# Extra TensorE work in the row-maximum transpose stage (`mrow`) of the second attention's groups

A Trainium2 kernel in raw Bass, reviewed for correctness before it was run.

## The reference

~~~python
import numpy as np
import jax
import jax.numpy as jnp
def _softmax(x, axis=-1):
    return jax.nn.softmax(x, axis=axis)
def _gelu(x):
    return jax.nn.gelu(x, approximate=True)
def _silu(x):
    return jax.nn.silu(x)
def _sigmoid(x):
    return jax.nn.sigmoid(x)
def _layernorm(x, axis=-1, eps=1e-05):
    m = jnp.mean(x, axis=axis, keepdims=True)
    v = jnp.var(x, axis=axis, keepdims=True)
    return (x - m) / jnp.sqrt(v + eps)
def _scatter_add(tgt, idx, src, axis=0):
    return tgt.at[idx].add(src)
def _segment_sum(src, seg, n):
    return jax.ops.segment_sum(src, seg, n)
kernel_name = 'mk_hybrid_d1_jaxref_r8_6499fb'
def setup_inputs(seed: int=0):
    np.random.seed(seed)
    _w = jnp.asarray
    def _L0_attn_a_setup():
        import jax, jax.numpy as jnp
        import numpy as np
        import math
        D_MODEL = 128
        N_HEADS = 16
        HEAD_DIM = D_MODEL // N_HEADS
        ROT_DIM = min(32, D_MODEL // 4)
        def _xavier(key, fan_in, fan_out):
            lim = math.sqrt(6.0 / (fan_in + fan_out))
            return jax.random.uniform(key, (fan_in, fan_out), jnp.float32, -lim, lim)
        key = jax.random.key(seed)
        ks = jax.random.split(key, 6)
        x = jax.random.normal(ks[0], (2, 256, D_MODEL), jnp.float32)
        Wq = _xavier(ks[1], D_MODEL, D_MODEL)
        Wk = _xavier(ks[2], D_MODEL, D_MODEL)
        Wv = _xavier(ks[3], D_MODEL, D_MODEL)
        Wr = _xavier(ks[4], D_MODEL, N_HEADS * ROT_DIM)
        Wo = _xavier(ks[5], D_MODEL, D_MODEL)
        z = jnp.zeros((D_MODEL,), jnp.float32)
        zr = jnp.zeros((N_HEADS * ROT_DIM,), jnp.float32)
        return {'x': x, 'Wq': Wq, 'bq': z, 'Wk': Wk, 'bk': z, 'Wv': Wv, 'bv': z, 'Wr': Wr, 'br': zr, 'Wo': Wo, 'bo': z}
    _L0_attn_a_in = _L0_attn_a_setup()
    def _L0_attn_b_setup():
        import jax, jax.numpy as jnp
        import numpy as np
        NUM_HEADS = 16
        DEPTH = 0
        def rotate_half(x):
            x1, x2 = jnp.split(x, 2, axis=-1)
            return jnp.concatenate((-x2, x1), axis=-1)
        def rotary_tables(seq_len, rot_dim, dtype):
            inv_freq = 1.0 / 10000.0 ** (jnp.arange(0, rot_dim, 2, dtype=jnp.float32) / rot_dim)
            freqs = jnp.arange(seq_len, dtype=jnp.float32)[:, None] * inv_freq[None, :]
            emb = jnp.concatenate((freqs, freqs), axis=-1)
            return (emb.astype(dtype), jnp.cos(emb).astype(dtype), jnp.sin(emb).astype(dtype))
        key = jax.random.key(seed)
        ks = jax.random.split(key, 7)
        B, N, C = (1, 256, 128)
        hd = C // NUM_HEADS
        std_qkv = (1.0 / C) ** 0.5
        std_proj = (1.0 / (2 * C)) ** 0.5
        return {'x': jax.random.normal(ks[0], (B, N, C), dtype=jnp.float32), 'W_qkv': jax.random.normal(ks[1], (6 * C, C), dtype=jnp.float32) * std_qkv, 'W_proj': jax.random.normal(ks[2], (C, 2 * C), dtype=jnp.float32) * std_proj, 'lambda_q1': jax.random.normal(ks[3], (hd,), dtype=jnp.float32) * 0.1, 'lambda_q2': jax.random.normal(ks[4], (hd,), dtype=jnp.float32) * 0.1, 'lambda_k1': jax.random.normal(ks[5], (hd,), dtype=jnp.float32) * 0.1, 'lambda_k2': jax.random.normal(ks[6], (hd,), dtype=jnp.float32) * 0.1}
    _L0_attn_b_in = _L0_attn_b_setup()
    def _L0_ffn_setup():
        import jax, jax.numpy as jnp
        import numpy as np
        D_MODEL = 128
        D_HIDDEN = 512
        NUM_EXPERTS = 8
        B, T = (2, 256)
        key = jax.random.key(seed)
        ks = jax.random.split(key, 8)
        s = 0.02
        x = jax.random.normal(ks[0], (B, T, D_MODEL), dtype=jnp.float32)
        Wg = jax.random.normal(ks[1], (D_MODEL, NUM_EXPERTS), dtype=jnp.float32) * s
        bg = jnp.zeros((NUM_EXPERTS,), dtype=jnp.float32)
        W1 = jax.random.normal(ks[2], (NUM_EXPERTS, D_MODEL, D_HIDDEN), dtype=jnp.float32) * s
        b1 = jnp.zeros((NUM_EXPERTS, D_HIDDEN), dtype=jnp.float32)
        W2 = jax.random.normal(ks[3], (NUM_EXPERTS, D_HIDDEN, D_MODEL), dtype=jnp.float32) * s
        b2 = jnp.zeros((NUM_EXPERTS, D_MODEL), dtype=jnp.float32)
        return {'x': x, 'Wg': Wg, 'bg': bg, 'W1': W1, 'b1': b1, 'W2': W2, 'b2': b2}
    _L0_ffn_in = _L0_ffn_setup()
    _d = {'L0_attn_a_x': _L0_attn_a_in['x'], 'L0_attn_a_Wq': _L0_attn_a_in['Wq'], 'L0_attn_a_bq': _L0_attn_a_in['bq'], 'L0_attn_a_Wk': _L0_attn_a_in['Wk'], 'L0_attn_a_bk': _L0_attn_a_in['bk'], 'L0_attn_a_Wv': _L0_attn_a_in['Wv'], 'L0_attn_a_bv': _L0_attn_a_in['bv'], 'L0_attn_a_Wr': _L0_attn_a_in['Wr'], 'L0_attn_a_br': _L0_attn_a_in['br'], 'L0_attn_a_Wo': _L0_attn_a_in['Wo'], 'L0_attn_a_bo': _L0_attn_a_in['bo'], 'L0_attn_b_W_qkv': _L0_attn_b_in['W_qkv'], 'L0_attn_b_W_proj': _L0_attn_b_in['W_proj'], 'L0_attn_b_lambda_q1': _L0_attn_b_in['lambda_q1'], 'L0_attn_b_lambda_q2': _L0_attn_b_in['lambda_q2'], 'L0_attn_b_lambda_k1': _L0_attn_b_in['lambda_k1'], 'L0_attn_b_lambda_k2': _L0_attn_b_in['lambda_k2'], 'L0_ffn_Wg': _L0_ffn_in['Wg'], 'L0_ffn_bg': _L0_ffn_in['bg'], 'L0_ffn_W1': _L0_ffn_in['W1'], 'L0_ffn_b1': _L0_ffn_in['b1'], 'L0_ffn_W2': _L0_ffn_in['W2'], 'L0_ffn_b2': _L0_ffn_in['b2']}
    _x0 = _d['L0_attn_a_x']
    _d['L0_attn_a_x'] = jax.random.normal(jax.random.fold_in(jax.random.key(seed), 1), (8, 512, 128), dtype=_x0.dtype)
    del _x0
    return _d
def reference(L0_attn_a_x, L0_attn_a_Wq, L0_attn_a_bq, L0_attn_a_Wk, L0_attn_a_bk, L0_attn_a_Wv, L0_attn_a_bv, L0_attn_a_Wr, L0_attn_a_br, L0_attn_a_Wo, L0_attn_a_bo, L0_attn_b_W_qkv, L0_attn_b_W_proj, L0_attn_b_lambda_q1, L0_attn_b_lambda_q2, L0_attn_b_lambda_k1, L0_attn_b_lambda_k2, L0_ffn_Wg, L0_ffn_bg, L0_ffn_W1, L0_ffn_b1, L0_ffn_W2, L0_ffn_b2):
    def _L0_attn_a_ref(x, Wq, bq, Wk, bk, Wv, bv, Wr, br, Wo, bo):
        import jax, jax.numpy as jnp
        import numpy as np
        import math
        D_MODEL = 128
        N_HEADS = 16
        HEAD_DIM = D_MODEL // N_HEADS
        ROT_DIM = min(32, D_MODEL // 4)
        def _xavier(key, fan_in, fan_out):
            lim = math.sqrt(6.0 / (fan_in + fan_out))
            return jax.random.uniform(key, (fan_in, fan_out), jnp.float32, -lim, lim)
        B, S, _ = x.shape
        H, Dh, Dr = (N_HEADS, HEAD_DIM, ROT_DIM)
        q = (x @ Wq + bq).reshape(B, S, H, Dh)
        k = (x @ Wk + bk).reshape(B, S, H, Dh)
        v = (x @ Wv + bv).reshape(B, S, H, Dh)
        r = (x @ Wr + br).reshape(B, S, H, Dr)
        q = jnp.concatenate([q, r], axis=-1)
        k = jnp.concatenate([k, r], axis=-1)
        scale = 1.0 / math.sqrt(Dh + Dr)
        scores = jnp.einsum('bqhd,bkhd->bhqk', q * scale, k)
        attn = jax.nn.softmax(scores, axis=-1)
        out = jnp.einsum('bhqk,bkhd->bqhd', attn, v).reshape(B, S, H * Dh)
        return out @ Wo + bo
    def _L0_attn_b_ref(x, W_qkv, W_proj, lambda_q1, lambda_q2, lambda_k1, lambda_k2):
        import jax, jax.numpy as jnp
        import numpy as np
        NUM_HEADS = 16
        DEPTH = 0
        def rotate_half(x):
            x1, x2 = jnp.split(x, 2, axis=-1)
            return jnp.concatenate((-x2, x1), axis=-1)
        def rotary_tables(seq_len, rot_dim, dtype):
            inv_freq = 1.0 / 10000.0 ** (jnp.arange(0, rot_dim, 2, dtype=jnp.float32) / rot_dim)
            freqs = jnp.arange(seq_len, dtype=jnp.float32)[:, None] * inv_freq[None, :]
            emb = jnp.concatenate((freqs, freqs), axis=-1)
            return (emb.astype(dtype), jnp.cos(emb).astype(dtype), jnp.sin(emb).astype(dtype))
        B, N, C = x.shape
        H = NUM_HEADS
        hd = C // H
        scale = hd ** (-0.5)
        lambda_init = 0.8 - 0.6 * np.exp(-0.3 * DEPTH)
        qkv = jnp.einsum('bnc,dc->bnd', x, W_qkv)
        qkv = qkv.reshape(B, N, 6, H, hd).transpose(2, 0, 3, 1, 4)
        q = jnp.concatenate((qkv[0], qkv[1]), axis=-1)
        k = jnp.concatenate((qkv[2], qkv[3]), axis=-1)
        v = jnp.concatenate((qkv[4], qkv[5]), axis=-1)
        _, cos, sin = rotary_tables(N, 2 * hd, x.dtype)
        q = q * cos + rotate_half(q) * sin
        k = k * cos + rotate_half(k) * sin
        q1, q2 = jnp.split(q, 2, axis=-1)
        k1, k2 = jnp.split(k, 2, axis=-1)
        attn1 = jnp.einsum('bhid,bhjd->bhij', q1, k1) * scale
        attn2 = jnp.einsum('bhid,bhjd->bhij', q2, k2) * scale
        lam1 = jnp.exp(jnp.sum(lambda_q1 * lambda_k1))
        lam2 = jnp.exp(jnp.sum(lambda_q2 * lambda_k2))
        lam = (lam1 - lam2 + lambda_init).astype(x.dtype)
        probs = jax.nn.softmax(attn1, axis=-1) - lam * jax.nn.softmax(attn2, axis=-1)
        out = jnp.einsum('bhij,bhjd->bhid', probs, v)
        out = out.transpose(0, 2, 1, 3).reshape(B, N, 2 * C)
        out = jnp.einsum('bnd,cd->bnc', out, W_proj)
        return out
    def _L0_ffn_ref(x, Wg, bg, W1, b1, W2, b2):
        import jax, jax.numpy as jnp
        import numpy as np
        D_MODEL = 128
        D_HIDDEN = 512
        NUM_EXPERTS = 8
        B, T = (2, 256)
        gate_logits = jnp.einsum('btd,de->bte', x, Wg) + bg
        gate_scores = jax.nn.softmax(gate_logits, axis=-1)
        top1_idx = jnp.argmax(gate_scores, axis=-1)
        top1_mask = jax.nn.one_hot(top1_idx, NUM_EXPERTS, dtype=x.dtype)
        top1_weight = jnp.sum(gate_scores * top1_mask, axis=-1, keepdims=True)
        h = jax.nn.silu(jnp.einsum('btd,edh->bteh', x, W1) + b1)
        o = jnp.einsum('bteh,ehd->bted', h, W2) + b2
        y = jnp.sum(o * top1_mask[..., None], axis=2) * top1_weight
        return y
    x = L0_attn_a_x
    x = x + _L0_attn_a_ref(_layernorm(x, axis=-1), L0_attn_a_Wq, L0_attn_a_bq, L0_attn_a_Wk, L0_attn_a_bk, L0_attn_a_Wv, L0_attn_a_bv, L0_attn_a_Wr, L0_attn_a_br, L0_attn_a_Wo, L0_attn_a_bo)
    x = x + _L0_ffn_ref(_layernorm(x, axis=-1), L0_ffn_Wg, L0_ffn_bg, L0_ffn_W1, L0_ffn_b1, L0_ffn_W2, L0_ffn_b2)
    x = x + _L0_attn_b_ref(_layernorm(x, axis=-1), L0_attn_b_W_qkv, L0_attn_b_W_proj, L0_attn_b_lambda_q1, L0_attn_b_lambda_q2, L0_attn_b_lambda_k1, L0_attn_b_lambda_k2)
    x = x + _L0_ffn_ref(_layernorm(x, axis=-1), L0_ffn_Wg, L0_ffn_bg, L0_ffn_W1, L0_ffn_b1, L0_ffn_W2, L0_ffn_b2)
    return x
_drawn_inputs = setup_inputs
def setup_inputs(seed=0):
    import zlib
    import numpy as np
    out = dict(_drawn_inputs(seed))
    spreads = {'L0_attn_a_bq': (0.0, 0.8),
     'L0_attn_a_bk': (0.0, 0.8),
     'L0_attn_a_bv': (0.0, 0.1),
     'L0_attn_a_br': (0.0, 0.8),
     'L0_attn_a_bo': (0.0, 0.1),
     'L0_ffn_bg': (0.0, 0.391),
     'L0_ffn_b1': (0.0, 0.8),
     'L0_ffn_b2': (0.0, 0.1)}
    factors = {'L0_attn_b_lambda_q1': 8.0,
     'L0_attn_b_lambda_q2': 8.0,
     'L0_attn_b_lambda_k1': 8.0,
     'L0_attn_b_lambda_k2': 5.279,
     'L0_ffn_W1': 3.296,
     'L0_ffn_W2': 3.007}
    for name, (base, spread) in spreads.items():
        noise = np.random.default_rng([zlib.crc32(name.encode()), seed]).standard_normal(out[name].shape)
        drawn = base * np.exp(spread * noise) if base else spread * noise
        out[name] = jnp.asarray(drawn.astype(out[name].dtype))
    for name, factor in factors.items():
        out[name] = (out[name] * factor).astype(out[name].dtype)
    return out
~~~

## The kernel before

This version passed the check below.

Parts that the change does not touch are left out, as marked.

~~~python
from contextlib import ExitStack
import numpy as np
import concourse.bass as bass
from concourse import mybir
F32 = mybir.dt.float32
F16 = mybir.dt.float16
BF16 = mybir.dt.bfloat16
I32 = mybir.dt.int32
U32 = mybir.dt.uint32
ALU = mybir.AluOpType
ACT = mybir.ActivationFunctionType
AX = mybir.AxisListType.X
B = 8
S = 512
D = 128
T = B * S
NE = 8
FH = 512
FT = 4 * 7 + NE - 1
REG = 7 * S + 128
ROWW = 259
EPS = 1e-5
WEW = FH + 4 * D + D
BIAS = {"bv": (0, 128), "bo": (128, 128), "bg": (256, 8)}
BIASW = 3
NA, NBT = 6, 4
HLN = 8
DIRECT = 4
DIRECTS = 16 * 12
NB = 2 * B
NG = 4 * B + 8 * B
SCALE_A = float(1.0 / np.sqrt(40.0))
SCALE_B = float(8 ** -0.5)
SEGS = [(0, 3), (3, 8), (8, 14), (14, 16)]
NS = len(SEGS)
BLOCKS = [(k, t) for k, (lo, hi) in enumerate(SEGS) for t in range(4 * (hi - lo) + NE - 1)]
TAIL = [m for m, (k, t) in enumerate(BLOCKS) if k == NS - 1]
NM = len(BLOCKS)
M0 = TAIL[0]
OB = 0
RB = [1, 2, 3, 4, 5, 6, 7]
MOST = {"lead": 5, "score": 3, "smax": 3, "other": 3}
# ... lines 43 to 86 left out
AT_COUNT = [b + 1 if b < B else B + 2 * (b - B) + 2 for b in range(NB)]
GD = 17
RTN = 20
# ... lines 90 to 112 left out
STAGES = {
# ... lines 114 to 131 left out
TURN = 0.067
HOP = {"tensor": 0.189, "vector": 0.117, "scalar": 0.126, "gpsimd": 0.135, "sync": 0.045}
LANDS = {"direct": 2.5, "xload": 4.0, "setup": 3.0, "put": 5.5, "stack": 3.2, "mput": 2.0, "weights": 5.0, "rows": 4.2, "blank": 6.0, "weights_b": 4.0,
         "weights_p": 3.0, "wload": 14.0, "wstore": 8.0, "scatter": 4.0, "fill": 5.0, "send": 4.0}
FROM = [(19.77, 0.35), (33.0, 0.5), (82.0, 0.5), (100.00, 0.10)]
SHIFT = {"b_lo": -0.1, "columns": -0.35, "fhi": 0.5, "glogit": 0.5, "gplace": -0.25, "mix": 0.25, "mrow": -0.1, "ocopy": -0.25, "pv": 0.5,
         "rows": 0.5, "silu_t": 0.5, "smax": 0.35, "vproj": -0.25, "weigh": -0.35, "weights": -0.15, "wsum": -0.1, "xload": -0.25}
WEIGHT = {"tensor": 0.12, "vector": 0.0, "scalar": 0.02, "gpsimd": 0.0, "sync": 0.0}
# ... lines 140 to 145 left out
MAIN = ("smax", "rowmax", "score", "expo", "pv")
ENGINES = ("tensor", "vector", "scalar", "gpsimd", "sync")
def schedule(ticks=False):
# ... lines 149 to 570 left out
    LAST = [None]
    jobs = []
    last_of = {}
    def step(job, t):
        while True:
            ask = next(job, None)
            if ask is None:
# ... lines 578 to 669 left out
FIRST = {"split": 1, "feat": 1, "fhi": 1, "stack": DIRECT, "put": NA, "raw": NA * B, "xload": 4}
def build(nc, a):
    with ExitStack() as ctx:
        def sb(name, shape, dt):
            return ctx.enter_context(nc.sbuf_tensor(name, shape, dt))
        ps = ctx.enter_context(nc.psum_tensor("ps", [128, 8, 512], F32))
        ROW = sb("ROW", [128, 16, ROWW], F32)
        STK = sb("STK", [128, 16384], F16)
        V = sb("V", [128, 3, 4, 528], F32)
        P = sb("P", [128, 3, 4, 512], F32)
        BS = sb("BS", [128, BIASW * 128], BF16)
        OR = sb("OR", [128, 512], F32)
        AT = sb("AT", [128, 4, 256], F32)
        ATT = sb("ATT", [128, 2, 512], F32)
        HT = sb("HT", [128, 2, 512], F32)
        HL = sb("HL", [128, HLN, 2, 512], F16)
        RT = sb("RT", [128, 2, 2, 512], F32)
        OT = sb("OT", [128, 256], F32)
        FB = sb("FB", [128, NA + 18], F32)
        one = sb("one", [128, 2, 512], F16)
        WA = sb("WA", [128, 1024], F32)
        WG = sb("WG", [128, NE], F32)
        CS = sb("CS", [128, 2, 512], F32)
        idf = sb("idf", [128, 128], F32)
        ones = sb("ones", [128, 128], BF16)
        ones3 = sb("ones3", [128, 128], BF16)
        tri = sb("tri", [128, 128], BF16)
# ... lines 697 to 709 left out
        G = sb("G", [128, 3, 32], F32)
        g4 = sb("g4", [128, 5, 4], F32)
        OH = sb("OH", [128, 4, NE], F32)
        OHb = sb("OHb", [128, 4, NE], BF16)
        OFF = sb("OFF", [128, 2, 2, NE], F32)
# ... lines 715 to 725 left out
        X = sb("X", [128, 6, ROWW], F32)
        XT = sb("XT", [128, 4, 128], F32)
        WE = sb("WE", [128, 7, WEW], F32)
        Z = sb("Z", [128, 3, 512], F32)
        mean = sb("mean", [128, 128], F32)
        TH = sb("TH", [128, 3, 512], F32)
        xs = [nc.dram_tensor(f"xs{i}", [NE * REG + 128, ROWW], F32, kind="Internal").ap() for i in range(NS)]
        x2 = nc.dram_tensor("x2", [T, D], F32, kind="Internal").ap()
        qka = [nc.dram_tensor(f"qka{i}", [4, 960, 512], F16, kind="Internal").ap() for i in range(2)]
        qkb = [nc.dram_tensor(f"qkb{i}", [8, 128, 2, 512], F16, kind="Internal").ap() for i in range(2)]
        wx = nc.dram_tensor("wx", [NE * 128, WEW], F32, kind="Internal").ap()
        bsd = nc.dram_tensor("bsd", [3, BIASW * 128], BF16, kind="Internal").ap()
# ... lines 738 to 740 left out
        def sem(name):
            if name not in sems:
                sems[name] = ctx.enter_context(nc.semaphore(name))
# ... lines 744 to 751 left out
        SA = STK[:, :].rearrange("p (g w j n) -> p g w j n", g=4, w=2, j=4)
        SG = STK[:, 0:4096].rearrange("p (g w n) -> p g w n", g=4, w=2)
        LW = P[:, 0, :, :].rearrange("p j n -> p (j n)")[:, 0:960]
        LH = P[:, 1, :, :].bitcast(F16)
# ... lines 756 to 805 left out
        def _(eng):
# ... lines 807 to 823 left out
            def put(n):
                i, done = n % HLN, sem(f"pw{n % HLN}")
                hi, lo = HL[:, i, 0, :], HL[:, i, 1, :]
                if n < NA * B:
# ... lines 828 to 837 left out
                    else:
                        high = HL[:, i, 0:1, :].broadcast_to([128, 2, 512])
                        eng.dma_start(to[x - 2, 0:256, :].rearrange("(o r) n -> r o n", o=2), high).then_inc(done, 16)
                        eng.dma_start(to[x - 2, 480:864, :].rearrange("(o r) n -> r o n", o=3)[:, 0:3:2, :], high).then_inc(done, 16)
                        low = HL[:, i, 1:2, :].broadcast_to([128, 2, 512])
                        eng.dma_start(to[x - 2, 256:960, :].rearrange("(o r) n -> r o n", o=2)[0:128], low).then_inc(done, 16)
                    return
# ... lines 845 to 854 left out
            def stack(g):
                b, sl, gl = batch_of(g), g % 4, g - first_of(batch_of(g))
                on.wait_ge("st", scored_all[g - 4])
                for n in needs(g):
                    on.wait_ge(f"pw{n % HLN}", put_count(n))
                if b < B:
                    for w in range(2):
                        eng.dma_start(SA[0:120, sl, w].rearrange("p j n -> p (j n)"),
                                      qka[b % 2][gl, 480 * w:480 * w + 480, :].rearrange("(p j) n -> p (j n)", j=4)).then_inc(
                            sem(f"tp{sl}"), 16)
                else:
                    on.wait_ge("row24", 32)
                    eng.dma_start(SG[:, sl], qkb[b % 2][gl]).then_inc(sem(f"tp{sl}"), 16)
            def weights(m):
                k, t = BLOCKS[m]
                done = sem(f"ldw{weight_slot(m)}")
                w_ = block_place(m)[0]
                if k == NS - 1 and t < 5:
                    on.wait_ge("st", scored_all[4 * B - 1])
                on.wait_ge("wst0", 16)
                on.wait_ge("wst", 16 * (NE - 1))
                if weight_before(m) is not None:
                    on.wait_ge("fo", weight_before(m) + 1)
                if k == NS - 1 and t < NE:
                    eng.dma_start(w_, wx[128 * t:128 * t + 128, :]).then_inc(done, 16)
                    return
                on.wait_ge("rt", RTN * k + 18)
                at = FT + (t - NE if k == NS - 1 else t)
                v = eng.value_load(ri[0:1, k % 2, at:at + 1], min_val=0, max_val=(NE - 1) * 128)
                eng.dma_start(w_, wx[bass.ds(v, 128), :]).then_inc(done, 16)
            def wload(e):
                if e >= 2:
                    on.wait_ge("mix", 2 * (e - 2) + 2)
                if e >= 7:
                    on.wait_ge("wst0", 16)
                eng.dma_start(WE[:, e % 7, :], a["we"][128 * e:128 * e + 128, :]).then_inc(sem(f"wl{e % 2}"), 16)
                eng.dma_start(TH[:, e % 2, :], a["b1"][e].rearrange("(a n) -> a n", a=1).broadcast_to([128, FH])).then_inc(
                    sem(f"wl{e % 2}"), 16)
            def wstore(e):
                on.wait_ge("mix", 2 * e + 2)
                eng.dma_start(wx[128 * e:128 * e + 128, :], WE[:, e % 7, :]).then_inc(sem("wst" if e else "wst0"), 16)
            def rows(m):
                k, t = BLOCKS[m]
                x_ = block_place(m)[1]
                done, _ = x_sem(m)
                for b in range(max(SEGS[k][0], SEGS[k][1] - 4), SEGS[k][1]):
                    on.wait_ge(f"scat{b % 4}", 64 * (b // 4 + 1))
                if k == NS - 1:
                    on.wait_ge("st", scored_all[NG - 1])
                    on.wait_ge("blank", 16 * NE)
                    if t < NE:
                        eng.dma_start(x_, xs[k][REG * t:REG * t + 128, :]).then_inc(sem(done), 16)
                        return
                    on.wait_ge(*sent_sem(m - NE))
                else:
                    on.wait_ge("fill", 16 * NE * (k + 1))
                    if m >= 6:
                        on.wait_ge(*sent_sem(m - 6))
                on.wait_ge("pad", 16 * NS)
                on.wait_ge("rt", RTN * k + 20)
                at = t - NE if k == NS - 1 else t
                v = eng.value_load(ri[0:1, k % 2, at:at + 1], min_val=0, max_val=NE * REG)
                eng.dma_start(x_, xs[k][bass.ds(v, 128), :]).then_inc(sem(done), 16)
            def fill(k):
                on.wait_ge("rt", RTN * k + 2)
                for i in range(NE):
                    v = eng.value_load(ri[0:1, k % 2, 2 * FT + i:2 * FT + i + 1], min_val=i * REG, max_val=i * REG + 7 * S)
                    eng.dma_start(xs[k][bass.ds(v, 128), :], pad[:, :]).then_inc(sem("fill"), 16)
            def blank(i):
                k = NS - 1
                n = 4 * (SEGS[k][1] - SEGS[k][0])
                eng.dma_start(xs[k][i * REG:i * REG + 128 * n, :].rearrange("(t p) c -> p t c", p=128),
                              pad[:, :].rearrange("p (o c) -> p o c", o=1).broadcast_to([128, n, ROWW])).then_inc(sem("blank"), 16)
            def weights_b():
                on.wait_ge("pr", NA * B - 1)
                eng.dma_start(WA[:, 0:768], a["Wqkv"]).then_inc(sem("ld_wb"), 16)
            def weights_p():
                on.wait_ge("vp", B)
                on.wait_ge("op", B)
                eng.dma_start(WA[:, 768:1024].rearrange("p (c n) -> p c n", c=2), a["Wproj"]).then_inc(sem("ld_wp"), 16)
            def setup(i):
                if i in (0, 4, 5):
                    b = {0: 1, 4: 2, 5: 3}[i]
                    eng.dma_start(ROW[:, 4 * b:4 * b + 4, 128:256], x_v[:, 4 * b:4 * b + 4, :]).then_inc(sem(f"ld_x{b}"), 16)
                elif i == 1:
                    on.wait_ge("one", 2)
                    for sl in range(4):
                        eng.dma_start(SA[120:121, sl, 1].rearrange("p j n -> p (j n)"), one[0:4, 1, :]).then_inc(sem("row120"), 16)
                elif i == 2:
                    on.wait_ge("bs", 5)
                    eng.dma_start(bsd.rearrange("r (p c) -> p r c", p=128), bsp[:, :, :]).then_inc(sem("bsd"), 16)
                elif i == 3:
                    on.wait_ge("bsd", 16)
                    on.wait_ge("bz", 3)
                    eng.dma_start(BS[0:3, :], bsd).then_inc(sem("bsd"), 16)
                elif i == 6:
                    eng.dma_start(WG[:, :], a["Wg"]).then_inc(sem("ld_c"), 16)
                    eng.dma_start(CS[:, :, :], a["cs"]).then_inc(sem("ld_c"), 16)
                    eng.dma_start(c8[:, :], a["c8"]).then_inc(sem("ld_c"), 16)
                    eng.dma_start(e4[:, :], a["e4"]).then_inc(sem("ld_c"), 16)
                    eng.dma_start(tio[:, :], a["tio"]).then_inc(sem("ld_c"), 16)
                elif i == 7:
                    on.wait_ge("bz", 3)
                    for j in range(NS):
                        eng.dma_start(xs[j][NE * REG:NE * REG + 128, :], pad[:, :]).then_inc(sem("pad"), 16)
                elif i == 8:
                    for j, n in enumerate(("lq1", "lk1", "lq2", "lk2")):
                        eng.dma_start(lam[:, j, :], a[n].rearrange("(a n) -> a n", a=1).broadcast_to([128, 8])).then_inc(sem("ld_lam"), 16)
                else:
                    for j in range(2):
                        eng.dma_start(qkb[j].rearrange("g (j k) w n -> (g j) k (w n)", k=32)[:, 24:32, :],
                                      one[0:32, :, :].rearrange("p (o w) n -> p o (w n)", o=1).broadcast_to([32, 8, 1024])).then_inc(sem("row24"), 16)
            eng.dma_start(ROW[:, 0:4, 128:256], x_v[:, 0:4, :]).then_inc(sem("ld_x0"), 16)
            eng.dma_start(WA[:, 256:768], a["Wr"]).then_inc(sem("ld_wa"), 16)
            eng.dma_start(FB[:, :], a["fb"]).then_inc(sem("ld_wa"), 16)
            stages = dict(setup=setup, wload=wload, wstore=wstore, xload=xload, put=put, stack=stack, direct=direct, weights=weights, rows=rows, fill=fill, blank=blank, weights_b=weights_b,
                          weights_p=weights_p)
            for stage, index in order["sync"]:
                stages[stage](*index)
        @block.tensor
        def _(eng):
            on = On(eng)
            def bank_for(stage, *index):
                bank, free = bank_of(stage, *index)
                for name, value in free:
                    on.wait_ge(name, value)
                return bank
            def hturn(b):
                on.wait_ge("ap0", 4 * (b + 1))
                on.wait_ge("cst", 5)
                bank = bank_for("hturn", b)
                for i in range(4):
                    mm = eng.transpose(ps[:, bank, 128 * i:128 * i + 128], ROW[:, 4 * (b % 4) + i, 0:128], idf[:, :])
                mm.then_inc(sem("ht"), 1)
            def lead(i):
                bank = bank_for("lead", i)
                on.wait_ge("ld_wa", 112)
                on.wait_ge("htc", 1)
                eng.matmul(ps[0:120, bank, :], LW[:, 120 * i:120 * i + 120], HT[:, 0, :], start=True, stop=True).then_inc(sem("lp"), 1)
            def feat(n):
                bank = bank_for("feat", n)
                if n < NA * B:
                    b, x = n // NA, first_column(n)
                    on.wait_ge("ld_wa", 112)
                else:
                    b, x = B + (n - NA * B) // NBT, (n - NA * B) % NBT
                    on.wait_ge("ld_wb", 16)
                on.wait_ge("htc", b + 1)
                eng.matmul(ps[:, bank, :], WA[:, 128 * x:128 * x + 128], HT[:, b % 2, :], start=True, stop=True).then_inc(sem("pr"), 1)
            def vproj(b, c):
                bank = bank_for("vproj", b, c)
                on.wait_ge("htc", b + 1)
                if b < B:
                    on.wait_ge("bsd", 32)
                    o, n = BIAS["bv"]
                    eng.matmul(ps[:, bank, :], ones3[:, :], BS[:, o:o + n].rearrange("p (o n) -> p o n", o=1).broadcast_to([128, 4, 128]),
                               start=True, stop=False, skip_group_check=True)
                    for i in range(4):
                        mm = eng.matmul(ps[:, bank, 128 * i:128 * i + 128], HT[:, b % 2, 128 * i:128 * i + 128], WA[:, 768:896],
                                        start=False, stop=(i == 3), skip_group_check=True)
                else:
                    for i in range(2):
                        t = 2 * c + i
                        mm = eng.matmul(ps[:, bank, 256 * i:256 * i + 256], HT[:, b % 2, 128 * t:128 * t + 128], WA[:, 512:768],
                                        start=True, stop=True)
                mm.then_inc(sem("vp"), 1)
            def smax(g, c):
                sl, qt = g % 4, c // 4
                bank = bank_for("smax", g, c)
                if g == 0:
                    on.wait_ge("ll", 2 * (c % 4 + len(ring["smax", (g, c)])))
                elif c == 0:
                    on.wait_ge(f"tp{sl}", tp_count(g))
                for i in range(len(ring["smax", (g, c)])):
                    j = c % 4 + i
                    if g < 4 * B:
                        l_, r_ = SA[0:120, sl, 0, j, 128 * qt:128 * qt + 128], SA[0:120, sl, 1, j, :]
                    else:
                        l_, r_ = SG[32 * j:32 * j + 32, sl, 0, 128 * qt:128 * qt + 128], SG[32 * j:32 * j + 32, sl, 1, :]
                    mm = eng.matmul(ps[:, bank + i, :], l_, r_, start=True, stop=True)
                mm.then_inc(sem("sm"), 1)
            def mrow(g):
                bank = bank_for("mrow", g)
                on.wait_ge("mx", reduced_all[g])
                eng.transpose(ps[0:16, bank, 0:128], Mb[:, g % 2, :], idf[:, :]).then_inc(sem("mt"), 1)
            def score(g, kt, j):
                sl = g % 4
                on.wait_ge(f"mr{sl}", 16 * (g // 4 + 1))
                if g < 4 * B:
                    on.wait_ge("row120", 64)
                bank = bank_for("score", g, kt, j)
                for i in range(len(ring["score", (g, kt, j)])):
                    h = j + i
                    if g < 4 * B:
                        l_, r_ = SA[0:121, sl, 1, h, 128 * kt:128 * kt + 128], SA[0:121, sl, 0, h, :]
                    else:
                        l_, r_ = SG[32 * h:32 * h + 32, sl, 1, 128 * kt:128 * kt + 128], SG[32 * h:32 * h + 32, sl, 0, :]
                    mm = eng.matmul(ps[:, bank + i, :], l_, r_, start=True, stop=True)
                mm.then_inc(sem("st"), 1)
            def pv(g, kt):
                b, hh = batch_of(g), g % 4
                if kt == 0:
                    on.wait_ge("oc", out_count(g) - 1 if not half_of_pair(g) else out_count(g))
                    on.wait_ge("vb", v_count(b))
                st = 4 * g + kt
                on.wait_ge("exp", scored_step[g, kt])
                for j in range(4):
                    at = 32 * (8 * (hh // 2) + 2 * j + hh % 2) + (16 if hh % 2 == 0 else 0) if b < B else 20 * (4 * hh + j)
                    mm = eng.matmul(ps[32 * j:32 * j + 32, OB, :], V[:, b % 3, kt, at:at + 32], P[:, st % 3, j, :],
                                    start=(kt == 0 and (b >= B or hh % 2 == 0)), stop=(kt == 3 and not half_of_pair(g)))
                mm.then_inc(sem("pv"), 1)
            def oturn(g):
                bank = bank_for("oturn", g)
                on.wait_ge("oc", out_count(g))
                for i in range(4):
                    mm = eng.transpose(ps[:, bank, 128 * i:128 * i + 128], OR[:, 128 * i:128 * i + 128], idf[:, :])
                mm.then_inc(sem("ot"), 1)
            def aturn(b, c):
                bank = bank_for("aturn", b, c)
                on.wait_ge("nm", 2 * out_count(end_of(b)))
                if b >= B:
                    on.wait_ge("join", added(end_of(b)))
                for i in range(4):
                    mm = eng.transpose(ps[:, bank, 128 * i:128 * i + 128], AT[:, i, 128 * c:128 * c + 128], idf[:, :])
                mm.then_inc(sem("at"), 1)
            def oproj(b):
                bank = bank_for("oproj", b)
                on.wait_ge("atc", AT_COUNT[b])
                if b < B:
                    o, n = BIAS["bo"]
                    eng.matmul(ps[:, bank, :], ones3[:, :], BS[:, o:o + n].rearrange("p (o n) -> p o n", o=1).broadcast_to([128, 4, 128]),
                               start=True, stop=False, skip_group_check=True)
                    for i in range(4):
                        mm = eng.matmul(ps[:, bank, 128 * i:128 * i + 128], ATT[:, 0, 128 * i:128 * i + 128], WA[:, 896:1024],
                                        start=False, stop=(i == 3), skip_group_check=True)
                else:
                    on.wait_ge("ld_wp", 16)
                    for i in range(4):
                        for c in range(2):
                            mm = eng.matmul(ps[:, bank, 128 * i:128 * i + 128], ATT[:, c, 128 * i:128 * i + 128],
                                            WA[:, 768 + 128 * c:896 + 128 * c], start=(c == 0), stop=(c == 1))
                mm.then_inc(sem("op"), 1)
            def gturn(b):
                bank = bank_for("gturn", b)
                on.wait_ge("ap1", 4 * (b + 1))
                for i in range(4):
                    mm = eng.transpose(ps[:, bank, 128 * i:128 * i + 128], ROW[:, 4 * (b % 4) + i, 0:128], idf[:, :])
                mm.then_inc(sem("gt"), 1)
            def glogit(b):
                bank = bank_for("glogit", b)
                on.wait_ge("gc", b + 1)
                on.wait_ge("ld_c", 80)
                o, n = BIAS["bg"]
                eng.matmul(ps[:, bank, 0:32], ones3[:, :], BS[:, o:o + n].rearrange("p (o n) -> p o n", o=1).broadcast_to([128, 4, NE]),
                           start=True, stop=False, skip_group_check=True)
                for i in range(4):
                    mm = eng.matmul(ps[:, bank, 8 * i:8 * i + 8], ATT[:, 0, 128 * i:128 * i + 128], WG[:, :], start=False,
                                    stop=(i == 3), skip_group_check=True)
                mm.then_inc(sem("gm"), 1)
            def gplace(b):
                bank = bank_for("gplace", b)
                on.wait_ge("gd", GD * b + 6)
                on.wait_ge("cst", 7)
                eng.matmul(ps[:, bank, 0:32], tri[:, :], OHb[:, :, :].rearrange("p t n -> p (t n)"), start=True, stop=False,
                           skip_group_check=True)
                for i in range(3):
                    eng.matmul(ps[:, bank, 8 * i + 8:32].rearrange("p (t n) -> p t n", n=NE), ones[:, :],
                               OHb[:, i:i + 1, :].broadcast_to([128, 3 - i, NE]), start=False, stop=(i == 2), skip_group_check=True)
                for i in range(4):
                    mm = eng.matmul(ps[:, bank, 32:40], ones[:, :], OHb[:, i, :], start=(i == 0), stop=(i == 3))
                mm.then_inc(sem("gp"), 1)
            def xturn(m):
                bank = bank_for("xturn", m)
                on.wait_ge(*x_sem(m))
                eng.transpose(ps[:, bank, 0:128], block_place(m)[1][:, 0:128], idf[:, :]).then_inc(sem("ft"), 1)
            def up(m):
                w_, _, xt_, _, _ = block_place(m)
                bank = bank_for("up", m)
                on.wait_ge("xt", m + 1)
                on.wait_ge(f"ldw{weight_slot(m)}", weight_count(m))
                for c in range(4):
                    mm = eng.matmul(ps[:, bank, 128 * c:128 * c + 128], w_[:, 128 * c:128 * c + 128], xt_, start=True, stop=True)
                mm.then_inc(sem("fu"), 1)
            def wsum(e):
                bank = bank_for("wsum", e)
                on.wait_ge("mean", 1)
                on.wait_ge(f"wl{e % 2}", 32 * (e // 2 + 1))
                eng.matmul(ps[:, bank, :], mean[:, :], WE[:, e % 7, 0:FH], start=True, stop=True).then_inc(sem("ws"), 1)
            def down(m):
                w_, _, _, z, _ = block_place(m)
                bank = bank_for("down", m)
                on.wait_ge(*ready("fs", m))
                for c in range(4):
                    mm = eng.matmul(ps[:, bank, 0:128], z[:, 128 * c:128 * c + 128], w_[:, FH + D * c:FH + D * c + D],
                                    start=(c == 0), stop=(c == 3))
                mm.then_inc(sem("fo"), 1)
            on.wait_ge("cst", 6)
            for i in range(21):
                eng.matmul(ps[:, OB, :], ones[:, :], ones[:, :].rearrange("p (o n) -> p o n", o=1).broadcast_to([128, 4, 128]),
                           start=True, stop=True)
            stages = dict(lead=lead, hturn=hturn, feat=feat, vproj=vproj, smax=smax, mrow=mrow, score=score,
                          pv=pv, oturn=oturn, aturn=aturn, oproj=oproj, gturn=gturn, glogit=glogit, gplace=gplace, wsum=wsum, xturn=xturn, up=up,
                          down=down)
            for stage, index in order["tensor"]:
                stages[stage](*index)
        @block.scalar
        def _(eng):
            on = On(eng)
            def hcopy(b):
                on.wait_ge("ht", b + 1)
                if b >= 2:
                    on.wait_ge("pr", tiles_of(b - 2)[-1])
                    on.wait_ge("vp", v_count(b - 2))
                eng.copy(HT[:, b % 2, :], ps[:, bank_of("hturn", b)[0], :]).then_inc(sem("htc"), 1)
            def lead_hi(i):
                on.wait_ge("lp", i + 1)
                on.wait_ge("ld_wa", 112)
                w = i % 2
                eng.activation(LH[0:120, i // 2, 512 * w:512 * w + 512], ps[0:120, bank_of("lead", i)[0], :], ACT.Identity,
                               bias=FB[0:120, NA + 8 + i:NA + 9 + i], scale=FB[0:120, NA + 16 + w:NA + 17 + w]).then_inc(sem("lh"), 1)
            def fhi(n):
                on.wait_ge("pr", n)
                on.wait_ge("ld_wa", 112)
                if n >= 5:
                    on.wait_ge("split", n - 4)
                at = first_column(n)
                eng.activation(RT[:, n // 2 % 2, n % 2, :], ps[:, bank_of("feat", n)[0], :], ACT.Identity, bias=FB[:, at:at + 1]).then_inc(
                    sem("fhi"), 1)
            def raw(n):
                p = (n - NA * B) // 2
                on.wait_ge("pr", n)
                on.wait_ge("split", NA * B - 1)
                if p:
                    on.wait_ge("bhi", p)
                    on.wait_ge("blo", p)
                eng.copy(RT[:, n % 2, 0, :], ps[:, bank_of("feat", n)[0], :]).then_inc(sem("raw"), 1)
            def b_hi(p):
                on.wait_ge("ro2", p + 1)
                for h in range(2):
                    n = NA * B + 2 * p + h
                    on.wait_ge(f"pw{n % HLN}", put_count(n - HLN))
                    hi = eng.copy(HL[:, n % HLN, 0, :], RT[:, h, 0, :])
                hi.then_inc(sem("bhi"), 1)
            def vcopy(b, c):
                bank = ps[:, bank_of("vproj", b, c)[0], :]
                on.wait_ge("vp", v_count(b) - (1 if b >= B and c == 0 else 0))
                if b in (0, 1, 2, B, B + 1, B + 2):
                    on.wait_ge("col", 2 * b + 2 if b < B else b - B + 7)
                else:
                    on.wait_ge("pv", 4 * end_of(b - 3) + 4)
                if b < B:
                    vo = V[:, b % 3, :, 16:528].rearrange("p t (h c) -> p t h c", c=32)[:, :, :, 0:8]
                    eng.copy(vo, bank.rearrange("p (t h c) -> p t h c", t=4, c=8)).then_inc(sem("vb"), 1)
                else:
                    for i in range(2):
                        vo = V[:, b % 3, 2 * c + i, 0:320].rearrange("p (h c) -> p h c", c=20)[:, :, 0:16].rearrange("p h (o c) -> p h o c", o=2)
                        cp = eng.copy(vo, bank[:, 256 * i:256 * i + 256].rearrange("p (o h c) -> p h o c", o=2, c=8))
                    cp.then_inc(sem("vb"), 1)
            def mcopy(g):
                on.wait_ge("mt", g + 1)
                if g >= 2:
                    on.wait_ge(f"mr{(g - 2) % 4}", 16 * ((g - 2) // 4 + 1))
                eng.mul(Mt[0:16, g % 2, :], ps[0:16, bank_of("mrow", g)[0], 0:128], -1.0).then_inc(sem("mc"), 1)
            def mput(g):
                sl, z = g % 4, g % 2
                on.wait_ge("mc", g + 1)
                on.wait_ge(f"tp{sl}", tp_count(g))
                dst = SA[120:121, sl, 0].rearrange("p j n -> p (j n)") if g < 4 * B else SG[24:128:32, sl, 0, :]
                eng.dma_start(dst, Mt[0:16, z, :]).then_inc(sem(f"mr{sl}"), 16)
            def expo(g, kt, j):
                st, bank, n = 4 * g + kt, bank_of("score", g, kt, j)[0], len(ring["score", (g, kt, j)])
# ... lines 1226 to 1288 left out
        def _(eng):
# ... lines 1290 to 1334 left out
            def normal(g):
# ... lines 1336 to 1342 left out
                if not second_half(g):
# ... lines 1344 to 1348 left out
                    eng.tensor_tensor(ao, o3[:, :, 0:dv].rearrange("p (t j) c -> p t j c", t=4), per_head.rearrange(
                        "p (t j o) -> p t j o", t=4, o=1).broadcast_to([128, 4, heads // 4, dv]), ALU.mult).then_inc(sem("nm"), 1)
                    return
                on.wait_ge("lam", 4)
# ... lines 1353 to 1355 left out
                eng.scalar_tensor_tensor(out=OT[:, :].rearrange("p (n c) -> p n c", c=dv), in0=o3[:, :, 0:dv], scalar=lm[:, 5:6],
                                         in1=per_head.rearrange("p (n o) -> p n o", o=1).broadcast_to([128, 16, dv]), op0=ALU.mult,
                                         op1=ALU.mult).then_inc(sem("nm"), 1)
            def resid(b):
# ... lines 1360 to 1364 left out
            def bc(x):
                return x.rearrange("p (t o) -> p t o", o=1).broadcast_to([128, 4, NE])
            def row(x):
                return x.rearrange("p (o n) -> p o n", o=1).broadcast_to([128, 4, NE])
            def gate_max(b):
                lg = ps[:, bank_of("glogit", b)[0], 0:32].rearrange("p (t n) -> p t n", t=4)
# ... lines 1371 to 1417 left out
            def route(k, i):
                b, tl, n, at = SEGS[k][1] - 1, k == NS - 1, n_blocks(k), RTN * k
                Cn, rk = OFF[:, b % 2, 1, :], ri[:, k % 2, :]
                cm = cmp[:, 0:n, :]
                tb = tio[:, 0:n].rearrange("p (t o) -> p t o", o=1).broadcast_to([128, n, NE])
                def every(x):
                    return x.rearrange("p (o n) -> p o n", o=1).broadcast_to([128, n, NE])
                def scan(d, src, to, value):
                    on.wait_ge("rt", at + value)
# ... lines 1427 to 1522 left out
        def _(eng):
# ... lines 1524 to 1606 left out
            eng.memset(ones3[0:3, :], 1.0).then_inc(sem("cst"), 1)
            eng.memset(ones[:, :], 1.0).then_inc(sem("cst"), 1)
            eng.memset(mean[:, :], -1.0 / 128).then_inc(sem("mean"), 1)
            eng.memset(up1[:, :], 1.0).then_inc(sem("up1"), 1)
            on.wait_ge("cst", 6)
            eng.affine_select(out=tri[:, :], in_=ones[:, :], compare_op=ALU.is_gt, fill=0.0, base=0, pattern=[[1, 128]],
                              channel_multiplier=-1).then_inc(sem("cst"), 1)
            eng.memset(BS[:, :].bitcast(U32), 0).then_inc(sem("bz"), 1)
# ... lines 1615 to 1624 left out
def tables():
# ... lines 1626 to 1628 left out
    cs = np.ascontiguousarray(np.tile(cs.transpose(2, 0, 1), (16, 1, 1)))
    c8 = np.tile(np.arange(NE, 0, -1, dtype=np.float32), (128, 1))
    tio = np.tile(np.arange(FT, dtype=np.float32), (128, 1))
    e4 = np.tile(np.arange(NE, dtype=np.float32) * REG, (128, 1))
    return cs, c8, e4, tio
def kernel(**inputs):
# ... lines 1635 to 1641 left out
    we = np.concatenate([i[pf + "W1"],
                         i[pf + "W2"].reshape(NE, 4, 128, D).transpose(0, 2, 1, 3).reshape(NE, 128, 4 * D),
                         np.broadcast_to(i[pf + "b2"][:, None, :], (NE, 128, D))], axis=2)
    def by_row(x, c):
        heads = np.moveaxis(x.reshape(x.shape[:-1] + (2, 4, 2, c)), -3, -1)
# ... lines 1647 to 1671 left out
    aps = {k[3:]: nc.dram_tensor(k, v.shape, mybir.dt.from_np(v.dtype), kind="ExternalInput").ap() for k, v in arrays.items()}
    aps["out"] = nc.dram_tensor("out0", (T, D), F32, kind="ExternalOutput").ap()
# ... lines 1674 to 1677 left out
~~~

## The change

For the groups of the differential attention (`g >= 4 * B`), `mrow` now follows its small transpose with a bf16 matmul of ones against ones into the unused columns 128 to 511 of the same bank. The stage already owns that bank, so no new bank, buffer or semaphore is needed. The product is never read. Its purpose is to keep the PE array active while the negated maxima travel through ScalarE and a DMA before `score` can start, so that the clock stays warm.

~~~diff
--- before.py
+++ after.py
@@ -1036,8 +1036,11 @@
             def mrow(g):
                 bank = bank_for("mrow", g)
                 on.wait_ge("mx", reduced_all[g])
                 eng.transpose(ps[0:16, bank, 0:128], Mb[:, g % 2, :], idf[:, :]).then_inc(sem("mt"), 1)
+                if g >= 4 * B:
+                    eng.matmul(ps[:, bank, 128:512], ones[:, :], ones[:, :].rearrange("p (o n) -> p o n", o=1).broadcast_to([128, 3, 128]),
+                               start=True, stop=True)
             def score(g, kt, j):
                 sl = g % 4
                 on.wait_ge(f"mr{sl}", 16 * (g // 4 + 1))
                 if g < 4 * B:
~~~

## The check

The check is the build for the chip, then a run in the instruction-level simulator with its race detector on. The run must end, and the outputs must be finite and agree with the reference within bounds. The ways it can end:

A. it passes
B. a data race: two accesses to the same memory (SBUF, PSUM or DRAM) that nothing orders, a PSUM bank conflict among them
C. a semaphore race: a wait that different increments can meet, or an increment or clear that is not ordered with a wait and can change what the wait sees
D. deadlock or hang: instructions wait on each other for ever, whether the build finds the cycle, the simulator stops, or the run times out
E. NaN or inf turns up in an output or on the way
F. wrong values: finite, but they differ from the reference by more than the check allows
G. a read of memory that was never written or still holds another tile's data, or an access out of bounds
H. the build refuses the kernel: no space, an operand or instruction that the hardware rules do not allow, or a check of the builder such as low-precision accumulation
I. the chip stops the program with an error

## The review, before the run

The change adds one matmul per `mrow(g)` with `g >= 32`. `NG = 4 * B + 8 * B` is 96, so it runs 64 times, for g = 32 to 95. It has no wait of its own and no `then_inc`.

**Bank of `mrow`, TensorE write against ScalarE read (highest risk).**
- The transpose writes `ps[0:16, bank, 0:128]` and carries `.then_inc(sem("mt"), 1)`. The new matmul follows in program order and writes `ps[:, bank, 128:512]`.
- On ScalarE, `mcopy(g)` does `on.wait_ge("mt", g + 1)` and then reads `ps[0:16, bank_of("mrow", g)[0], 0:128]`. The g+1-th `mt` increment comes from the transpose, so ScalarE is released before the filler is known to be done.
- Nothing makes the filler wait for `mc`, and nothing makes `mcopy` wait for the filler. The two are unordered.
- The bytes are disjoint: columns 0-127 against 128-511. The bank is the same, and partitions 0-15 lie in quadrant 0, which the 128-partition filler also writes.
- The Trainium skill's "PSUM — Partial Sum Buffer" says that a TensorE write and a ScalarE read on one bank and quadrant collide even on disjoint columns, and that ordering must be by bank, not address.
- The overlap can be real in time. The filler streams 384 columns, about 160 ns at 2.4 GHz and 320 ns at 1.2 GHz, right behind the transpose. The kernel's own model puts the tensor hop at 0.189 µs.
- Other multi-instruction PE stages, such as `aturn`, `up`, `gplace` and `vproj`, put the increment on the last `mm`. Here it sits on the instruction before the last.

**Reuse of the bank before and after.** `bank_for("mrow", g)` waits for earlier readers before the transpose, and the filler comes later on the same engine. The next PE writer of the bank follows the filler in PE order. Its reader waits on a later PE increment, so the filler is complete by then. The 21 opening matmuls into `OB` already rely on the same in-order argument. Safe.

**Written-bits.** `start=True` clears the bits of the bank but not its data, so the transposed maxima survive. `gplace` already opens a second `start=True` group at columns 32:40 while columns 0:32 wait to be read. Stale values of 128.0 in columns 128-511 go unread, because the visible later users of ring banks begin with `start=True` or a transpose over what is read. The accumulating `pv` uses `OB` = 0, which is outside `RB`. Safe.

**Operands and shape.** `ones` is a bf16 [128, 128] tile, set before `on.wait_ge("cst", 6)` at the head of the tensor stream. The broadcast [128, 3, 128] gives 384 columns, matching 128:512, within one bank. The opening matmuls use the same form with 4 repeats. No uninitialised read and no build objection.

**Semaphores and deadlock.** No count changes: `mt` still rises once per g, and `mcopy` still waits for g+1. The filler waits on nothing, so it cannot close a cycle. Every PE increment after it is only delayed by a few hundred nanoseconds.

**Numerics.** All products are finite and discarded, and no SBUF data changes.

The least trusted place is the new `eng.matmul(ps[:, bank, 128:512], ...)` against the read in `mcopy`. It passes only if the detector compares PSUM accesses by byte and not by bank.

Chances: A 0.19, B 0.74, C 0.01, D 0.01, E 0.01, F 0.01, G 0.01, H 0.01, I 0.01.

Forecast: B.

## The result

The version failed with a data race.

~~~text
PsumBankConflict: PSUM bank conflict (core 0): Activation READ(ps) and the earlier PE WRITE(ps) both use PSUM bank 2, partitions 0-31, and nothing orders them: the earlier instruction is PE instruction #2170 and engine Activation is only synchronized with PE instructions through #2169. Two engines may not access one 2048-byte PSUM bank within the same 32-partition quadrant at the same time, reads included and whether or not their bytes overlap (here partitions 0-127 on PE and 0-15 on Activation): the bank is one single-ported RAM per partition and the hardware does not arbitrate. On trn2 the NEFF runs to completion and NRT reports TRAINIUM_NC_ERROR_TYPE_PSUM_COLLISION (NRT_EXEC_COMPLETED_WITH_ERR, code 1004), a colliding read can return corrupted data and a colliding Activation or DVE write is mostly dropped; measured for every pairing of a PE write, an Activation read or write and a DVE read or write in one block, clean across quadrants and across banks. Order the two with a semaphore wait, or put them on different banks. (neuron-cc's scheduler fences such pairs, in a pass concourse does not run; Tile serializes the accesses to each PSUM bank.)
Prior Instruction I-6964 :  PE Matmult out=[dt.float32@ps_set+1152:[[4096, 128], [1, 384]]] in=[dt.bfloat16@ones_set:[[128, 128], [0, 3], [1, 128]], dt.bfloat16@ones_set:[[128, 128], [1, 128]]] start_tensor_calc=True stop_tensor_calc=True tile_size=(128, 128) tile_position=(0, 0) 
Current Instruction I-15343 : ACT Activation wait:S[mr2]>=128 out=[dt.float16@Mt_set:[[256, 16], [1, 128]]] in=[dt.float32@ps_set+1024:[[4096, 16], [1, 128]], 0, -1, 0] func=ActivationFunctionType.Identity  update:S[mc]++1
~~~

## The repair

A later version passed the same check. Against the failing version:

~~~diff
--- before.py
+++ after.py
@@ -1029,23 +1029,23 @@
                     j = c % 4 + i
                     if g < 4 * B:
                         l_, r_ = SA[0:120, sl, 0, j, 128 * qt:128 * qt + 128], SA[0:120, sl, 1, j, :]
                     else:
                         l_, r_ = SG[32 * j:32 * j + 32, sl, 0, 128 * qt:128 * qt + 128], SG[32 * j:32 * j + 32, sl, 1, :]
                     mm = eng.matmul(ps[:, bank + i, :], l_, r_, start=True, stop=True)
                 mm.then_inc(sem("sm"), 1)
             def mrow(g):
                 bank = bank_for("mrow", g)
+                if g >= 4 * B:
+                    eng.matmul(ps[:, bank, :], ones[:, :], ones[:, :].rearrange("p (o n) -> p o n", o=1).broadcast_to([128, 4, 128]),
+                               start=True, stop=True)
                 on.wait_ge("mx", reduced_all[g])
                 eng.transpose(ps[0:16, bank, 0:128], Mb[:, g % 2, :], idf[:, :]).then_inc(sem("mt"), 1)
-                if g >= 4 * B:
-                    eng.matmul(ps[:, bank, 128:512], ones[:, :], ones[:, :].rearrange("p (o n) -> p o n", o=1).broadcast_to([128, 3, 128]),
-                               start=True, stop=True)
             def score(g, kt, j):
                 sl = g % 4
                 on.wait_ge(f"mr{sl}", 16 * (g // 4 + 1))
                 if g < 4 * B:
                     on.wait_ge("row120", 64)
                 bank = bank_for("score", g, kt, j)
                 for i in range(len(ring["score", (g, kt, j)])):
                     h = j + i
                     if g < 4 * B:
~~~

## Why

**The fault.** In the failing version `mrow(g)` emits two PE instructions into one bank, and the semaphore sits on the first of them:

- `eng.transpose(ps[0:16, bank, 0:128], ...).then_inc(sem("mt"), 1)`
- `eng.matmul(ps[:, bank, 128:512], ...)`, with no `then_inc`, for `g >= 4 * B`

On ScalarE, `mcopy(g)` does `on.wait_ge("mt", g + 1)` and then reads `ps[0:16, bank_of("mrow", g)[0], 0:128]`. That wait is met when the transpose completes. It says nothing about the matmul behind it, and no wait in `mcopy` covers that matmul.

**Matching the message.**
- The PE write is at `ps_set+1152`. With 512 columns per bank, 1152 = 2 * 512 + 128, so it is bank 2 from column 128. The pattern `[1, 384]` runs to the bank's end. This is the added matmul.
- The Activation read is at `ps_set+1024`, which is bank 2, column 0, 16 partitions by 128 columns. It writes `Mt_set` with scale -1 and increments `mc`. This is the `eng.mul` of `mcopy`.
- Its wait is `S[mr2]>=128`. In `mcopy` the wait is on `mr{(g - 2) % 4}` for `16 * ((g - 2) // 4 + 1)`. The value 128 gives (g - 2) // 4 = 7, and slot 2 gives g - 2 = 30, so g = 32. That is `4 * B`, the first trip on which the added branch runs.
- Activation is synchronized through PE instruction #2169, and the conflicting write is #2170. The instruction just before the added matmul in the PE stream is the transpose that carries `mt`, which fits that gap of one.

The columns are disjoint, but the matmul covers partitions 0-127 and the read covers 0-15. They share quadrant 0 of bank 2, and the detector compares by bank and quadrant.

**The repair.** The line that removes the fault is the move: the ones matmul now comes before `on.wait_ge("mx", ...)` and before the transpose. The transpose with `mt` is then the last PE write of the stage. Matmuls complete in program order, as the Trainium skill's "TensorE: Matmul & The Clock Gate" states, so `mt` reaching g + 1 now means that both writes are done. `mcopy` needs no change. This is a real ordering and not a way round the checker.

`bank_for("mrow", g)` still stands ahead of both instructions, so the moved matmul waits for the bank's earlier readers, just as the transpose did.

The widening from `ps[:, bank, 128:512]` with 3 repeats to `ps[:, bank, :]` with 4 has no part in the cure. It became permissible because the transpose now overwrites columns 0 to 127 of partitions 0 to 15 afterwards. The move also places the filler ahead of the wait for the row maxima instead of behind the transpose, so it occupies the PE at a different moment.

A smaller change would keep the order and put `.then_inc(sem("mt"), 1)` on the matmul for `g >= 4 * B`, at the price of releasing `mcopy` later (not run).

**Not settled.** The report names one pair, on g = 32. The same code runs for g = 32 to 95, but the generated order of the ScalarE stages is in lines left out. A later trip could be ordered by another wait that happens to come between. Nothing shown says whether the filler makes the kernel faster in either position.

## On a chip

Yes, it can fail there if the two overlap in time: the Trainium skill's "PSUM — Partial Sum Buffer" reports that a TensorE write and a ScalarE read on one bank and quadrant raise `PSUM_COLLISION` (status 1004), disjoint columns included, and that colliding reads mostly return wrong data. Here the damaged data would be the negated row maxima that `mcopy` puts into `Mt`. This rests on that page and the tool message, since no chip run is shown.

## The review in hindsight

The review forecast the right letter and the right pair of instructions. The deciding step was to ask which PE instruction releases the reader: "The g+1-th `mt` increment comes from the transpose, so ScalarE is released before the filler is known to be done." It then compared the two accesses by bank and quadrant instead of by column, noting that partitions 0-15 lie in the quadrant that the filler also writes. The contrast with `aturn`, `up`, `gplace` and `vproj`, which put the increment on the last `mm`, pointed to the same line.

One step was thinner than it reads. "The two are unordered" was concluded from the waits of `mcopy` and of the filler alone. A wait on a later PE increment, placed between in the ScalarE stream, could have ordered some trips. That stream's order is in lines left out, so the step could only be made likely. The message confirms it for g = 32, where Activation is synchronized "only" through #2169.

## What to carry to other kernels

When an instruction is added to a stage that already signals, check whether it comes after the instruction that carries the increment. That increment does not order the reader it releases with anything behind it. In PSUM, compare the accesses by bank and 32-partition quadrant: unused columns of a bank that another engine is about to read are not free space. On TensorE, whose matmuls complete in program order, the version that passed puts the extra write before the signalling instruction and after the waits that free the bank; check the completion order before doing the same on another engine or a DMA queue.
